# A change to a kernel

A Trainium2 kernel in raw Bass. Each change is traced through the code before it is run; then its result is given, and at the end why.

## The inputs

The reference program's inputs, by name, type and shape:

~~~text
x: float32 [128, 32, 256]
ctx_1024: float32 [128, 257, 256]
L0_xattn_Wq: float32 [256, 256]
L0_xattn_bq: float32 [256]
L0_xattn_Wk: float32 [256, 256]
L0_xattn_bk: float32 [256]
L0_xattn_Wv: float32 [256, 256]
L0_xattn_bv: float32 [256]
L0_xattn_Wo: float32 [256, 256]
L0_xattn_bo: float32 [256]
L0_attn_w_Q: float32 [256, 256]
L0_attn_w_K: float32 [256, 256]
L0_attn_w_V: float32 [256, 256]
L0_ffn_router_w: float32 [8, 256]
L0_ffn_w_gate: float32 [8, 512, 256]
L0_ffn_w_up: float32 [8, 512, 256]
L0_ffn_w_down: float32 [8, 256, 512]
L1_xattn_Wq: float32 [256, 256]
L1_xattn_Wo: float32 [256, 256]
L1_attn_W_qkv: float32 [256, 3072]
L1_attn_W_out: float32 [1024, 256]
L1_ffn_weight: float32 [256, 256]
~~~

## The kernel

This version passes the check below. Parts that the changes do not touch are left out, as marked.

~~~python
from contextlib import ExitStack
import numpy as np
import concourse.bass as bass
from concourse import mybir
F32 = mybir.dt.float32
F32R = mybir.dt.float32r
BF16 = mybir.dt.bfloat16
U32 = mybir.dt.uint32
I32 = mybir.dt.int32
ALU = mybir.AluOpType
ACT = mybir.ActivationFunctionType
AX_X = mybir.AxisListType.X
P = 128
B, T, D = 128, 32, 256
S = 257
# ... lines 16 to 19 left out
G = B * T // P
GPS = 4
# ... lines 22 to 27 left out
HG = 4
# ... lines 29 to 33 left out
CHUNK, ROUTE_STEPS = 16, 12
# ... lines 35 to 50 left out
    def at(self, *event):
        assert self.events[self.raised] == event, (self.name, self.events[self.raised], event)
        self.raised += 1
        return self.sem, self.by
class Engine:
    def __init__(self, do):
        self.do, self.seen = do, {}
    def wait_ge(self, count, *event):
        value = count.value[event]
        if self.seen.get(count.name, 0) < value:
            self.do.wait_ge(count.sem, value)
            self.seen[count.name] = value
class Ring:
    def __init__(self, tiles):
        self.tiles, self.n, self.emptied, self.holds = tiles, 0, [None] * len(tiles), {}
    def take(self, what, count, *event):
        slot = self.n % len(self.tiles)
        self.n += 1
        before, self.emptied[slot] = self.emptied[slot], (count, *event)
        self.holds[what] = self.tiles[slot]
        return self.tiles[slot], before
    def __getitem__(self, what):
        return self.holds[what]
class NormSignals:
    def __init__(self, count, name, tags):
        on_act = [t for t in tags if t in ("s0", "moe")]
        self.stats, self.aggr = (count(f"{name}_{n}", grid(tags, range(SG), range(GPS))) for n in ("stats", "aggr"))
        self.var, self.rstd, self.xn = (count(f"{name}_{n}", grid(tags, range(SG))) for n in ("var", "rstd", "xn"))
        self.mean, self.shift = (count(f"{name}_{n}", grid(on_act, range(SG))) for n in ("mean", "shift"))
        self.T = count(f"{name}_T", grid(tags, range(SG), range(KD)))
class Signals:
    def __init__(self, nc, stack):
# ... lines 83 to 92 left out
        for tag, names in (("x0", "kvqo"), ("s0", "qkv"), ("moe", ("router",)), ("x1", "qo"),
                           ("s1", ("qkv0", "qkv1", "qkv2", "out"))):
            for n in names:
                self.w_in[tag, n] = count(f"w_in_{tag}_{n}", [(i,) for i in range(pieces_of(tag, n))], 16)
        pieces = [(tag, n, i) for tag, n in self.w_in if n not in ("o", "router") and tag != "s0" for i in range(pieces_of(tag, n))]
# ... lines 98 to 116 left out
        self.t_xT, self.s_x0 = count("t_xT", grid(s, k)), count("s_x0", grid(g))
# ... lines 118 to 120 left out
        self.s_v = count("s_v", grid(("s1",), g, half))
# ... lines 122 to 128 left out
        self.plan = count("plan", [*grid(("scan",), range(6)), ("place",), ("tiles",), *grid(("ends",), range(4)), *grid((
            "all_places", "at_own", "slot", "tile_f", "tile", "row", "passed", "owner", "w_at", "over", "pair", "second",
# ... lines 131 to 141 left out
        self.r_qkv_ps = count("r_qkv_ps", [(n, i, c) for n in g for i, c in ((0, 0), (0, 1), (1, 0), (1, 1), (2, 0), (2, 1))])
# ... lines 143 to 147 left out
        self.bit_w_in, self.bit_w, self.bit_sum = count("bit_w_in", [()], 16), count("bit_w", grid(range(6))), count("bit_sum", [()])
# ... lines 149 to 177 left out
class Weight(Split):
    def __init__(self, nc, stack, s, tag, name, dram, stages):
        shape = list(dram.shape)
        super().__init__(nc, stack, f"w_{name}_{tag}", [P, int(np.prod(shape[1:]))])
# ... lines 182 to 184 left out
    def load(self, sp):
        for i, stage in enumerate(self.stages):
            sp.do.dma_start(stage[:, 0:self.columns], self.dram[:, i * self.columns:(i + 1) * self.columns]).then_inc(
                *self.s.w_in[self.tag, self.name].at(i))
    def split_hi(self, act):
        for i, stage in enumerate(self.stages):
            c = slice(i * self.columns, (i + 1) * self.columns)
            act.wait_ge(self.s.w_in[self.tag, self.name], len(self.stages) - 1)
            act.do.activation(self.hi[:, c], stage[:, 0:self.columns], ACT.Copy).then_inc(*self.s.w_hi.at(self.tag, self.name, i))
    def split_lo(self, dve):
        for i, stage in enumerate(self.stages):
            c = slice(i * self.columns, (i + 1) * self.columns)
            dve.wait_ge(self.s.w_in[self.tag, self.name], len(self.stages) - 1)
            dve.wait_ge(self.s.w_hi, self.tag, self.name, i)
            dve.do.tensor_tensor(self.lo[:, c], stage[:, 0:self.columns], self.hi[:, c].bitcast(F32), ALU.subtract).then_inc(
                *self.s.w_lo.at(self.tag, self.name, i))
# ... lines 201 to 206 left out
class LayerNorm:
    def __init__(self, nc, stack, s, tag, X, consts, dest, buffers=1, on_act=False):
        self.s, self.tag, self.X, self.consts, self.dest = s, tag, X, consts, dest
        self.c, self.on_act = s.norms[tag], on_act
        t = lambda n, shape: stack.enter_context(nc.sbuf_tensor(f"ln_{n}_{tag}", shape, F32))
# ... lines 212 to 219 left out
    def take_stats(self, dve, i, j):
        c, tag = self.c, self.tag
        dve.do.bn_stats(self.stats[:, j, :], self.X[:, GPS * i + j, :]).then_inc(*c.stats.at(tag, i, j))
        dve.wait_ge(c.stats, tag, i, j)
        dve.do.bn_aggr(self.mv[:, j, :], self.stats[:, j, :]).then_inc(*c.aggr.at(tag, i, j))
        if j == GPS - 1:
            dve.wait_ge(c.aggr, tag, i, j)
            if self.on_act and i:
                dve.wait_ge(c.shift, tag, i - 1)
            dve.do.tensor_scalar(self.var[:, :], self.mv[:, :, 1], LN_EPS, None, ALU.add).then_inc(*c.var.at(tag, i))
            if self.on_act:
                dve.do.tensor_scalar(self.minus_mean[:, :], self.mv[:, :, 0], -1.0, None, ALU.mult).then_inc(*c.mean.at(tag, i))
    def root(self, pool, i):
        c, tag = self.c, self.tag
        pool.wait_ge(c.var, tag, i)
        if self.on_act and i:
            pool.wait_ge(c.xn, tag, i - 1)
        pool.do.tensor_tensor(self.rstd[:, :], self.var[:, :], self.consts["minus_half"][:, :], ALU.pow).then_inc(*c.rstd.at(tag, i))
        if self.on_act:
            pool.wait_ge(c.rstd, tag, i)
            pool.wait_ge(c.mean, tag, i)
            pool.do.tensor_tensor(self.shift[:, :], self.minus_mean[:, :], self.rstd[:, :], ALU.mult).then_inc(*c.shift.at(tag, i))
    def scale(self, dve, i):
        c, tag = self.c, self.tag
        dve.wait_ge(c.rstd, tag, i)
        if i >= len(self.xn):
            dve.wait_ge(c.T, tag, i - len(self.xn), KD - 1)
        for j in range(GPS):
            ins = dve.do.tensor_scalar(self.rows(i)[:, j, :], self.X[:, GPS * i + j, :], self.mv[:, j, 0:1],
                                       self.rstd[:, j:j + 1], ALU.subtract, ALU.mult)
        ins.then_inc(*c.xn.at(tag, i))
    def scale_on_act(self, act, i):
        c, tag = self.c, self.tag
        act.wait_ge(c.shift, tag, i)
        if i >= len(self.xn):
            act.wait_ge(c.T, tag, i - len(self.xn), KD - 1)
        for j in range(GPS):
            ins = act.do.activation(self.rows(i)[:, j, :], self.X[:, GPS * i + j, :], ACT.Identity, bias=self.shift[:, j:j + 1],
                                    scale=self.rstd[:, j:j + 1])
        ins.then_inc(*c.xn.at(tag, i))
# ... lines 260 to 266 left out
    def turn(self, pe, i, k, ring):
        bank, emptied = ring.take(("xT", i, k), self.s.xT_lo, self.tag, i, k)
        self.turn_to(pe, i, k, bank, emptied)
    def at(self, t, i, k):
        return t[:, k, :] if t.shape[2] == GPS * P else t[:, k, i * GPS * P:(i + 1) * GPS * P]
# ... lines 272 to 284 left out
class CrossAttention:
    def __init__(self, nc, stack, s, tag, X, ctx, consts, mats, biases, first, share=None, y_out=None):
        self.s, self.tag, self.X, self.ctx, self.consts, self.biases, self.first = s, tag, X, ctx, consts, biases, first
        self.share, self.y_out = share, y_out
        def sb(name, shape, dt=F32):
            return stack.enter_context(nc.sbuf_tensor(f"{name}_{tag}", shape, dt))
        def split(name, shape):
            return Split(nc, stack, f"{name}_{tag}", shape)
        self.xT = split("xT", [P, KD, GPS * P])
        self.ln = LayerNorm(nc, stack, s, tag, X, consts, self.xT)
# ... lines 295 to 314 left out
        self.v_out = [nc.dram_tensor(f"v_out{i}_{tag}", (P, HG * SB * (XD + 1)), F32, kind="Internal").ap()
                      for i in range(4)] if self.v_is_k else None
        self.y_in = sb("y_in", [P, 2, GPS, D]) if y_out is not None else None
        self.ps = stack.enter_context(nc.psum_tensor(f"ps_score_{tag}", [P, HG, 512], F32))
        self.banks = Ring([stack.enter_context(nc.psum_tensor(f"ps_{i}_{tag}", [P, 512], F32)) for i in range(3)])
        self.ps_v = stack.enter_context(nc.psum_tensor(f"ps_v_{tag}", [P, 2, HG, XD + 1], F32))
    def sync(self, sp):
# ... lines 322 to 360 left out
        for n in self.of_ctx:
            self.w[n].load(sp)
        load_ctx(0)
        if self.first:
            load_constants, load_x = self.first
            load_constants(sp)
            self.w["q"].load(sp)
# ... lines 368 to 388 left out
    def tensor(self, pe):
        s, tag, w, banks = self.s, self.tag, self.w, self.banks
        def project_q(n, m):
            bank, emptied = banks.take(("q", n, m), s.q, tag, n, m, 1)
# ... lines 393 to 398 left out
        def project_k(b, m):
            bank, emptied = banks.take(("k", b, m), s.k, tag, b, m)
# ... lines 401 to 409 left out
        def project_v(b, j):
            bank, emptied = banks.take(("v", b, j), s.v, tag, b, j)
# ... lines 412 to 441 left out
        def turn_weighed(p):
            bank, emptied = banks.take(("weighed", p), s.attn, tag, p)
# ... lines 444 to 447 left out
        def project_out(a):
            out = [banks.take(("o", 2 * a + c), s.x_out, tag, 2 * a + c) for c in range(2)]
# ... lines 450 to 454 left out
            for r in range(HG):
                for c, (bank, _) in enumerate(out):
# ... lines 457 to 493 left out
    def scalar(self, act):
        s, tag, banks = self.s, self.tag, self.banks
        def q(n, m):
# ... lines 497 to 501 left out
            for x in range(2):
                act.do.activation(self.q[n % 2][:, m, :, x, :], banks["q", n, m][:, :].rearrange("p (s q) -> p s q", q=T),
                                  ACT.Identity, bias=self.bq[:, m, x:x + 1] if self.biases else 0.0,
                                  scale=self.consts["pair_scale"][:, x:x + 1]).then_inc(*s.q.at(tag, n, m, x))
# ... lines 506 to 532 left out
        for n in self.of_ctx:
            self.w[n].split_hi(act)
        for b in range(2):
            ctx_hi(b)
        for n in self.of_x:
            self.w[n].split_hi(act)
# ... lines 539 to 559 left out
    def vector(self, dve):
        s, tag, banks = self.s, self.tag, self.banks
        def find_max(b, half):
# ... lines 563 to 566 left out
            dve.do.tensor_reduce(self.neg_max[b % 2][:, r], self.ps[:, r, 0:S], AX_X, ALU.max, negate=True).then_inc(
# ... lines 568 to 599 left out
        def keep_attn(p):
# ... lines 601 to 605 left out
            if self.biases:
                dve.do.tensor_tensor(out, src, self.biases["v"][:, :].unsqueeze(2).to_broadcast([P, HG, T]), ALU.add).then_inc(
# ... lines 608 to 610 left out
        def add_out(g):
            dve.wait_ge(s.o_ps, tag, g // 2)
            dve.do.tensor_tensor(self.X[:, g, :], self.X[:, g, :], banks["o", g][:, 0:D], ALU.add).then_inc(*s.x_out.at(tag, g))
# ... lines 614 to 624 left out
        for n in self.of_ctx:
            self.w[n].split_lo(dve)
# ... lines 627 to 633 left out
        if self.y_in:
            dve.wait_ge(s.y_in, 0, 1)
            for n in range(2):
                for j in range(GPS):
                    ins = dve.do.scalar_tensor_tensor(out=self.X[:, j, :], in0=self.y_in[:, n, j, :], scalar=self.share[:, n, j:j + 1],
                                                      in1=self.X[:, j, :], op0=ALU.mult, op1=ALU.add)
                ins.then_inc(*s.y_first.at(n))
                dve.wait_ge(s.y_first, n)
        for j in range(GPS):
            self.ln.take_stats(dve, 0, j)
        for n in self.of_x:
            self.w[n].split_lo(dve)
        dve.wait_ge(s.pad, tag)
        turn_v(0)
        self.ln.scale(dve, 0)
# ... lines 649 to 653 left out
        for i in range(B + self.lag + 4):
            n, j = i // BPS + 1, i % BPS
            a, rest = divmod(i - self.lag - 10, BPS // 2)
            if not rest and a >= 0:
                add_out(2 * a)
                add_out(2 * a + 1)
# ... lines 660 to 675 left out
            if n < SG and j in (5, 6):
# ... lines 677 to 679 left out
                for half in range(GPS // 2):
                    self.ln.take_stats(dve, n, (j - 5) * (GPS // 2) + half)
            if n < SG and j == 7:
                self.ln.scale(dve, n)
    def gpsimd(self, pool):
# ... lines 685 to 693 left out
        def add_y(i, step):
# ... lines 695 to 700 left out
            else:
# ... lines 702 to 704 left out
                pool.do.tensor_tensor(self.X[:, g, :], self.X[:, g, :], y, ALU.add).then_inc(*(s.y_added if n else s.y_half).at(i))
# ... lines 706 to 711 left out
        self.ln.root(pool, 0)
        ctx_lo(2)
        for i in range(B + self.lag + 4):
# ... lines 715 to 717 left out
            if n < SG and j == 6:
                self.ln.root(pool, n)
# ... lines 720 to 724 left out
            if self.biases and not rest and a >= 0:
                for g in (2 * a, 2 * a + 1):
                    pool.wait_ge(s.x_out, tag, g)
                    pool.do.tensor_tensor(self.X[:, g, :], self.X[:, g, :], self.biases["o"][:, :], ALU.add).then_inc(
# ... lines 729 to 734 left out
class SelfSoftmax:
    def __init__(self, s, tag, order, tiles, score, scale, bound):
        self.s, self.tag, self.order, self.t, self.score, self.scale, self.bound = s, tag, order, tiles, score, scale, bound
# ... lines 738 to 741 left out
    def scores(self, pe, g, q_k):
        s, tag, R = self.s, self.tag, self.order.R
        if g:
            if self.bound is None:
# ... lines 746 to 753 left out
    def exponent(self, act, g):
        s, tag, e = self.s, self.tag, g % 2
        act.wait_ge(s.s_shift, tag, g)
        act.do.activation(self.t["prob"][e][:, :], self.t["shifted"][e][:, :], ACT.Exp,
                          scale=self.scale if self.bound is None else 1.0).then_inc(*s.s_exp.at(tag, g))
    def softmax(self, dve, g):
# ... lines 760 to 767 left out
        if self.bound is not None:
            for r in range(R):
                ins = dve.do.scalar_tensor_tensor(out=self.cell(t["shifted"][e][:, :])[:, r], in0=self.score[:, r], scalar=self.scale,
# ... lines 771 to 774 left out
        dve.do.tensor_reduce(self.stat(t["neg_max"][e][:, :]), src, AX_X, ALU.max, negate=True).then_inc(*s.s_max.at(tag, g))
        dve.wait_ge(s.s_max, tag, g)
        dve.do.tensor_tensor(self.cell(t["shifted"][e][:, :]), src,
                             self.stat(t["neg_max"][e][:, :]).unsqueeze(3).to_broadcast([P, R, NH, T]), ALU.add).then_inc(
# ... lines 779 to 783 left out
        dve.do.tensor_reduce(t["sums"][e][:, :], t["prob"][e][:, :].rearrange("p (h q) -> p h q", q=T), AX_X, ALU.add).then_inc(
# ... lines 785 to 790 left out
    def weigh(self, pe, g, out, v, dv):
        s, tag, probT = self.s, self.tag, self.t["probT"][g % 2]
        pe.wait_ge(s.s_probT, tag, g)
        for h in range(H):
            c0 = self.order.column[h]
            for b in range(BPG):
                rows = slice(b * T, (b + 1) * T)
                ins = pe.do.matmul(out[rows, h, :], probT[rows, c0:c0 + T], v[rows, h * dv:(h + 1) * dv], start=True, stop=True)
        ins.then_inc(*s.s_pv.at(tag, g))
# ... lines 800 to 809 left out
        at, self.free = self.free, self.free + -(-int(np.prod(shape[1:])) * 4 // 32) * 32
        assert self.free <= self.end
        return self.nc.alloc_sbuf_tensor_at(name, shape, F32, offset=at)
class SelfAttention0:
    def __init__(self, nc, stack, s, X, consts, mats, w):
# ... lines 815 to 817 left out
        self.ln = LayerNorm(nc, stack, s, "s0", X, consts, None, 2, on_act=True)
# ... lines 819 to 827 left out
        self.add = [sb(f"add{i}", [P, D]) for i in range(2)]
# ... lines 829 to 832 left out
    def load(self, sp):
        for n in "qkv":
            sp.do.dma_start(self.w[n][:, :, :], self.mats[n]).then_inc(*self.s.w_in["s0", n].at(0))
# ... lines 836 to 846 left out
    def turn(self, pe, i, k, banks):
        bank, emptied = banks.take(("xT", i, k), self.s.t_xT, i, k)
# ... lines 849 to 854 left out
    def project(self, pe, i, name, m, banks):
        bank, emptied = banks.take((name, i, m), self.s.t_kept[name], "s0", i, m)
# ... lines 857 to 863 left out
    def keep_q(self, act, i, m, banks):
# ... lines 865 to 868 left out
        for x in range(2):
            ins = act.do.activation(self.q[i % 2][:, m, :, x, :], banks["q", i, m][:, :].rearrange("p (n q) -> p n q", q=T), ACT.Copy,
                                    scale=self.consts["pair_scale"][:, x:x + 1])
# ... lines 872 to 900 left out
    def find_max(self, dve, g):
# ... lines 902 to 904 left out
        dve.do.tensor_reduce(self.neg_max[e][:, :, :], src, AX_X, ALU.max, negate=True).then_inc(*s.s_max.at("s0", g))
# ... lines 906 to 908 left out
        dve.do.tensor_tensor(self.shifted[e][:, :, :, :], src, self.neg_max[e][:, :, :].unsqueeze(3).to_broadcast([P, HG, BPG, T]),
                             ALU.add).then_inc(*s.s_shift.at("s0", g))
# ... lines 911 to 923 left out
    def weigh(self, pe, g):
        s, i = self.s, g // GPS
        pe.wait_ge(s.t_v_placed[i % 2], i, HG - 1)
        pe.wait_ge(s.s_probT, "s0", g)
        if g >= 2:
            pe.wait_ge(s.s_out, "s0", g - 2)
        out = self.weighed(g)
        for r in range(HG):
            for b in range(BPG):
                ins = pe.do.matmul(out[b * T:(b + 1) * T, r * HG:(r + 1) * HG, :], self.probT[g % 2][:, r, b, :],
                                   self.v_wide[i % 2][:, :, r, g % GPS * BPG + b, :], start=True, stop=True)
        ins.then_inc(*s.s_pv.at("s0", g))
    def normalise(self, dve, g):
        s, e, src = self.s, g % 2, self.weighed(g)
        dve.wait_ge(s.s_pv, "s0", g)
        dve.do.reciprocal(self.inv[e][:, :], src[:, :, XD]).then_inc(*s.s_inv.at("s0", g))
        if g >= 2:
            dve.wait_ge(s.s_x0, g - 2)
        dve.wait_ge(s.s_inv, "s0", g)
        dve.do.tensor_tensor(self.add[e][:, :].rearrange("p (h d) -> p h d", d=XD), src[:, :, 0:XD],
                             self.inv[e][:, :].unsqueeze(2).to_broadcast([P, H, XD]), ALU.mult).then_inc(*s.s_out.at("s0", g))
    def add_out(self, pool, g):
        pool.wait_ge(self.s.s_out, "s0", g)
        pool.do.tensor_tensor(self.X[:, g, :], self.X[:, g, :], self.add[g % 2][:, :], ALU.add).then_inc(*self.s.s_x0.at(g))
class Router:
    def __init__(self, nc, stack, s, X, consts, mats, kept, xn_out):
# ... lines 950 to 952 left out
        self.router = sb("router", [P, KD, E])
        self.ln = LayerNorm(nc, stack, s, "moe", X, consts, None, 2, on_act=True)
# ... lines 955 to 958 left out
    def load(self, sp):
        sp.do.dma_start(self.router[:, :, :], self.mats["router"]).then_inc(*self.s.w_in["moe", "router"].at(0))
# ... lines 961 to 964 left out
    def scale(self, act, i):
        if i >= 2:
            act.wait_ge(self.s.xn_left[i % 2], i - 2)
        self.ln.scale_on_act(act, i)
    def turn(self, pe, i, k, banks):
        bank, emptied = banks.take(("rows", i, k), self.s.m_xT, i, k)
# ... lines 971 to 976 left out
    def logits(self, pe, i, banks):
        s = self.s
        bank, emptied = banks.take(("logit", i), s.route, i, 1)
        pe.wait_ge(s.m_xT, i, KD - 1)
        pe.wait_ge(s.w_in["moe", "router"], 0)
        if emptied:
            pe.wait_ge(*emptied)
        for j in range(GPS):
            for k in range(KD):
                ins = pe.do.matmul(bank[:, j * E:(j + 1) * E], self.xT[i % 2][:, k, j * P:(j + 1) * P], self.router[:, k, :],
# ... lines 987 to 991 left out
    def shift(self, dve, i, banks):
# ... lines 993 to 995 left out
        dve.do.tensor_reduce(self.stat[:, 0, :], logit, AX_X, ALU.max, negate=True).then_inc(*s.route.at(i, 0))
        dve.wait_ge(s.route, i, 0)
        dve.do.tensor_tensor(self.logit[:, :, :], logit, self.stat[:, 0, :].unsqueeze(2).to_broadcast([P, GPS, E]), ALU.add).then_inc(
            *s.route.at(i, 1))
    def choose(self, dve, i):
        s, hot, both, share = self.s, self.kept.hot, self.kept.both, self.kept.share
# ... lines 1002 to 1004 left out
        dve.do.tensor_reduce(self.stat[:, 1, :], self.prob[:, :, :], AX_X, ALU.add).then_inc(*s.route.at(i, 2))
# ... lines 1006 to 1017 left out
        dve.do.tensor_tensor(self.stat[:, 2, :], self.top[:, :, 0], self.top[:, :, 1], ALU.add).then_inc(*s.route.at(i, 7))
# ... lines 1019 to 1031 left out
        dve.do.tensor_tensor(both[:, g, :], hot[:, 0, g, :], hot[:, 1, g, :], ALU.add).then_inc(*s.route.at(i, 11))
# ... lines 1033 to 1035 left out
        self.hot, self.both, self.share = keep("hot", [P, 2, G, E]), keep("both", [P, G, E]), keep("share", [P, 2, G])
class SelfAndRouter:
    def __init__(self, nc, stack, s, X, consts, mats, routed, w, xn_out):
        self.s, self.experts, self.w = s, mats["experts"], w
        self.self = SelfAttention0(nc, stack, s, X, consts, mats, w)
        self.router = Router(nc, stack, s, X, consts, mats, routed, xn_out)
        self.banks = Ring([stack.enter_context(nc.psum_tensor(f"ps_{i}_s0", [P, 512], F32)) for i in range(2)])
# ... lines 1043 to 1050 left out
    def sync(self, sp):
        a, router = self.self, self.router
        a.load(sp)
        router.load(sp)
        a.place_v(sp, 0)
        for g, now, j, after, rows, routed in self.steps():
            i = g // GPS
            if j == 3:
                if after is not None:
                    a.place_v(sp, after)
                if rows is not None:
                    router.leave_rows(sp, rows)
                if i < E_FIRST:
                    sp.do.dma_start(self.w.tile[:, i * W_EXPERT:(i + 1) * W_EXPERT], self.experts[i]).then_inc(*self.s.e_in.at(i))
        for i in range(2):
            sp.wait_ge(self.s.xn_left[i], SG - 2 + i)
    def tensor(self, pe):
        a, router, banks = self.self, self.router, self.banks
        for k in range(KD):
            a.turn(pe, 0, k, banks)
        for name in "qkv":
            for m in range(KD):
                a.project(pe, 0, name, m, banks)
# ... lines 1074 to 1079 stand in the diff
            if j == 0 and after is not None:
                for k in range(KD):
                    a.turn(pe, after, k, banks)
            if j == 1 and routed is not None:
                router.logits(pe, routed, banks)
# ... lines 1085 to 1102 stand in the diff
            if j == 0:
                if routed is not None:
                    for k in range(KD):
                        router.keep_turned(act, routed, k, banks)
                if after is not None:
                    for k in range(KD):
# ... lines 1109 to 1131 stand in the diff
            if j == 1 and routed is not None:
                router.shift(dve, routed, banks)
# ... lines 1134 to 1143 stand in the diff
                for m in range(KD):
# ... lines 1145 to 1163 stand in the diff
class Experts:
    def __init__(self, nc, stack, s, consts, mats, routed, w, xn_out, y_out):
        self.nc, self.s, self.consts, self.mats, self.hot, self.both = nc, s, consts, mats, routed.hot, routed.both
        self.xn_out, self.y_out = xn_out, y_out
        def sb(name, shape, dt=F32):
            return stack.enter_context(nc.sbuf_tensor(f"{name}_moe", shape, dt))
        def ps(name):
            return stack.enter_context(nc.psum_tensor(f"ps_{name}_moe", [P, 512], F32))
        self.w = w.tile
        self.scan = [sb(f"scan{i}", [P, 2 * G, E]) for i in range(2)]
        self.ends = [sb(f"ends{i}", [P, 2 * E]) for i in range(2)]
        self.place, self.at_own = sb("place", [P, G, E]), sb("at_own", [P, 2, G, E])
        self.slot, self.tile, self.tile_f, self.row = sb("slot", [P, 2 * G]), sb("tile", [P, 2 * G], BF16), sb("tile_f", [P, 2 * G]), sb("row", [P, 2 * G], BF16)
# ... lines 1177 to 1190 left out
        self.banks = Ring([ps(str(i)) for i in range(4)])
# ... lines 1192 to 1195 left out
    def tensor(self, pe):
        s, banks = self.s, self.banks
        def count():
            both = self.both[:, :, :].rearrange("p g e -> p (g e)")
            for what, table, taken in (("before", "below", (s.plan, "place")), ("all", "ones", (s.plan, "scan", 0))):
                bank, emptied = banks.take(what, *taken)
# ... lines 1202 to 1205 left out
        def code():
            bank, emptied = banks.take("coded", s.plan, "pair")
# ... lines 1208 to 1219 left out
        def turn_x(t):
            bank, emptied = banks.take(("x", t), s.x_inT, t)
# ... lines 1222 to 1236 left out
        def turn_hid(t):
            bank, emptied = banks.take(("hid", t), s.hidT, t)
# ... lines 1239 to 1244 left out
        def down(t, base):
            bank, emptied = banks.take(("y", t), s.y, t)
# ... lines 1247 to 1253 left out
        def expert_of(t):
            return self.nc.values_load(self.w_at[0:1, t:t + 1], engines=[mybir.EngineType.PE], min_val=0,
                                       max_val=(E - 1) * W_EXPERT, skip_runtime_bounds_check_because=
                                       "it is the number of experts whose tiles have all passed, at most E - 1, times W_EXPERT")
# ... lines 1258 to 1274 left out
    def scalar(self, act):
        s, banks = self.s, self.banks
# ... lines 1277 to 1282 left out
        for c in range(2 * G // CHUNK):
# ... lines 1284 to 1286 left out
            for j in range(CHUNK):
                ins = act.do.activation(self.coded[c % 2][:, j, 1, :], self.tile_hot[c % 2][:, j, :], ACT.Copy,
                                        scale=float(2 * G - c * CHUNK - j))
# ... lines 1290 to 1303 left out
    def vector(self, dve):
        s, banks = self.s, self.banks
        def prefix(tiles, size, shift, n, *name):
# ... lines 1307 to 1309 left out
            dve.do.tensor_tensor(at(out[0], now), at(out[1], now), at(out[1], moved), ALU.add).then_inc(*s.plan.at(*name))
            dve.wait_ge(s.plan, *name)
        def plan():
# ... lines 1313 to 1319 left out
            dve.do.tensor_tensor(self.place[:, :, :], banks["before"][:, 0:G * E].rearrange("p (g e) -> p g e", e=E),
                                 total[:, G - 1:2 * G - 1, :], ALU.add).then_inc(*s.plan.at("place"))
            dve.do.tensor_scalar(self.ends[1][:, E:], total[:, 2 * G - 1, :], 1.0 / P, (P / 2 - 0.5) / P, ALU.mult, ALU.add).then_inc(
                *s.plan.at("tiles"))
            dve.wait_ge(s.plan, "tiles")
            dve.do.tensor_scalar(self.ends[0][:, E:], self.ends[1][:, E:], ROUND, ROUND, ALU.add, ALU.subtract).then_inc(
# ... lines 1326 to 1330 left out
            dve.do.scalar_tensor_tensor(out=self.place[:, :, :], in0=ends[:, E - 1:2 * E - 1].unsqueeze(1).to_broadcast([P, G, E]),
                                        scalar=float(P), in1=self.place[:, :, :], op0=ALU.mult, op1=ALU.add).then_inc(
# ... lines 1333 to 1338 left out
            dve.do.tensor_reduce(self.slot[:, :], self.at_own[:, :, :, :].rearrange("p n g e -> p (n g) e"), AX_X, ALU.add).then_inc(
# ... lines 1340 to 1344 left out
            dve.do.tensor_scalar(self.tile[:, :], self.tile_f[:, :], ROUND, ROUND, ALU.add, ALU.subtract).then_inc(*s.plan.at("tile"))
            dve.wait_ge(s.plan, "tile")
            dve.do.scalar_tensor_tensor(out=self.row[:, :], in0=self.tile[:, :], scalar=-float(P), in1=self.slot[:, :], op0=ALU.mult,
                                        op1=ALU.add).then_inc(*s.plan.at("row"))
        def plan_experts():
# ... lines 1350 to 1353 left out
            dve.do.tensor_reduce(self.owner[:, :], self.passed[:, :, :], AX_X, ALU.add).then_inc(*s.plan.at("owner"))
# ... lines 1355 to 1357 left out
        def code(c):
# ... lines 1359 to 1365 left out
            dve.do.tensor_tensor(self.row_hot[c % 2][:, :, :], self.numbers[:, :].unsqueeze(1).to_broadcast(rows),
                                 self.row[:, n].unsqueeze(2).to_broadcast(rows), ALU.is_equal).then_inc(*s.row_hot.at(c))
# ... lines 1368 to 1370 left out
        def decode():
            code = banks["coded"]
            dve.wait_ge(s.decoded, 2 * G // CHUNK - 1)
            dve.do.tensor_scalar(self.over[:, :], code[:, N_TILES:2 * N_TILES], -float(P), float(2 * B * T + P - 1), ALU.mult,
                                 ALU.add).then_inc(*s.plan.at("over"))
# ... lines 1376 to 1381 left out
            dve.do.tensor_tensor(self.from_token[:, :], self.pair[:, :], self.over[:, :], ALU.add).then_inc(*s.plan.at("from_token"))
# ... lines 1383 to 1394 left out
        dve.wait_ge(s.plan, "row")
# ... lines 1396 to 1432 left out
class BitLinear:
    def __init__(self, nc, stack, s, X, consts, weight, banks, out):
        self.s, self.X, self.consts, self.weight, self.banks, self.out = s, X, consts, weight, banks, out
        def sb(name, shape, dt=F32):
            return stack.enter_context(nc.sbuf_tensor(f"{name}_bit", shape, dt))
        self.w32 = sb("w32", [P, KD * D])
        self.row = sb("row", [P, 1])
        self.wscale, self.inv_scale = sb("scale", [P, 1]), sb("inv_scale", [P, 1])
        self.wq = sb("wq", [P, KD * D], BF16)
        self.stats, self.mv = sb("stats", [P, G, 6]), sb("mv", [P, G, 2])
        self.var, self.rstd, self.top, self.inv, self.back = (sb(n, [P, G]) for n in ("var", "rstd", "top", "inv", "back"))
        self.xn = [sb(f"xn{i}", [P, GPS, D]) for i in range(2)]
        self.zT = [sb(f"zT{i}", [P, D], BF16) for i in range(3)]
    def load(self, sp):
        sp.do.dma_start(self.w32[:, :], self.weight.rearrange("p a b -> p (a b)")).then_inc(*self.s.bit_w_in.at())
    def store(self, sp, i):
# ... lines 1449 to 1461 stand in the diff
        dve.wait_ge(s.bit_w, 1)
        dve.do.reciprocal(self.inv_scale[:, :], self.wscale[:, :]).then_inc(*s.bit_w.at(2))
        dve.wait_ge(s.bit_w, 2)
        dve.do.tensor_scalar(w32[:, :], w32[:, :], self.inv_scale[:, 0:1], ROUND, ALU.mult, ALU.add).then_inc(*s.bit_w.at(3))
        dve.wait_ge(s.bit_w, 3)
        dve.do.tensor_scalar(w32[:, :], w32[:, :], ROUND, 1.0, ALU.subtract, ALU.min).then_inc(*s.bit_w.at(4))
        dve.wait_ge(s.bit_w, 4)
        dve.do.tensor_scalar(self.wq[:, :], w32[:, :], -1.0, None, ALU.max).then_inc(*s.bit_w.at(5))
    def take_stats(self, dve, g):
        s = self.s
        dve.wait_ge(s.s_x1, g)
        dve.do.bn_stats(self.stats[:, g, :], self.X[:, g, :]).then_inc(*s.bit_stats.at(g))
        dve.wait_ge(s.bit_stats, g)
        dve.do.bn_aggr(self.mv[:, g, :], self.stats[:, g, :]).then_inc(*s.bit_aggr.at(g))
        if g % GPS == GPS - 1:
            sg = slice(g - GPS + 1, g + 1)
            dve.wait_ge(s.bit_aggr, g)
            dve.do.tensor_scalar(self.var[:, sg], self.mv[:, sg, 1], LN_EPS, None, ALU.add).then_inc(*s.bit_var.at(g // GPS))
    def root(self, pool, i):
        sg = slice(i * GPS, (i + 1) * GPS)
        pool.wait_ge(self.s.bit_var, i)
        pool.do.tensor_tensor(self.rstd[:, sg], self.var[:, sg], self.consts["minus_half"][:, :], ALU.pow).then_inc(
            *self.s.bit_rstd.at(i))
    def quantise(self, dve, i):
# ... lines 1486 to 1494 left out
        dve.do.tensor_reduce(self.top[:, sg], xn[:, :, :], AX_X, ALU.max, apply_absolute_value=True).then_inc(*s.bit_top.at(i))
        dve.wait_ge(s.bit_top, i)
        dve.do.tensor_scalar(self.top[:, sg], self.top[:, sg], 1e-8, None, ALU.add).then_inc(*s.bit_a.at(i))
# ... lines 1498 to 1501 left out
    def round_z(self, dve, i):
# ... lines 1503 to 1511 left out
        dve.do.tensor_scalar(xn[:, :, :], xn[:, :, :], ROUND, ROUND, ALU.add, ALU.subtract).then_inc(*s.bit_z.at(i))
    def turn(self, pe, g):
        bank, emptied = self.banks.take(("z", g), self.s.bit_zT, g)
# ... lines 1515 to 1526 left out
    def product(self, pe, g):
        bank, emptied = self.banks.take(("bit_y", g), self.s.bit_x, g)
        pe.wait_ge(self.s.bit_zT, g)
        pe.wait_ge(self.s.bit_w, 5)
# ... lines 1531 to 1536 left out
    def add(self, dve, g):
        dve.wait_ge(self.s.bit_y_ps, g)
        dve.wait_ge(self.s.bit_back, g // GPS)
        dve.do.scalar_tensor_tensor(out=self.X[:, g, :], in0=self.banks["bit_y", g][:, 0:D], scalar=self.back[:, g:g + 1],
                                    in1=self.X[:, g, :], op0=ALU.mult, op1=ALU.add).then_inc(*self.s.bit_x.at(g))
class SelfAttention1:
    def __init__(self, nc, stack, s, X, consts, mats, out):
        self.s, self.X, self.consts = s, X, consts
        tag = self.tag = "s1"
        def sb(name, shape, dt=F32):
            return stack.enter_context(nc.sbuf_tensor(f"{name}_{tag}", shape, dt))
        self.xT = [Split(nc, stack, f"xT{i}_{tag}", [P, KD, GPS * P]) for i in range(2)]
        self.ln = LayerNorm(nc, stack, s, tag, X, consts, None)
# ... lines 1550 to 1562 left out
        self.banks = Ring([stack.enter_context(nc.psum_tensor(f"ps_{i}_{tag}", [P, 512], F32)) for i in range(4)])
# ... lines 1564 to 1566 left out
        self.bit = BitLinear(nc, stack, s, X, consts, mats["bit"], self.banks, out)
        flat = lambda a: a[:, :, :].rearrange("p a b -> p (a b)")
        self.wqkv = [Weight(nc, stack, s, tag, f"qkv{i}", mats["qkv"][i], m)
                     for i, m in enumerate(([flat(a) for a in self.qT], [flat(a) for a in self.kT], self.v))]
        self.wout = Weight(nc, stack, s, tag, "out", mats["out"], [flat(a) for a in self.bit.xn])
    def turns(self, g, i, c):
        return (g * 4 + i * 2 + c) % 2
    def turn_before(self, g, i, c):
        n = g * 4 + i * 2 + c - 2
        return (n // 4, n // 2 % 2, n % 2) if n >= 0 else None
    def steps(self):
        for g in range(G + 2 + 2 * GPS):
# ... lines 1579 to 1587 stand in the diff
    def tensor(self, pe):
        s, tag, banks, ident = self.s, self.tag, self.banks, self.consts["ident"]
        def project(g, i, c):
            n, j = g // GPS, g % GPS
            if i == 2:
                bank, emptied = banks.take(("qkv", g, i, c), s.s_v, tag, g, c)
            else:
                bank, emptied = banks.take(("qkv", g, i, c), s.r_swap, g, i, c)
            self.ln.await_turned(pe, n)
            if emptied:
                pe.wait_ge(*emptied)
            self.wqkv[i].await_split(pe)
            split_product(pe, bank[:, :], lambda k: self.xT[n % 2].pair(lambda a: a[:, k, j * P:(j + 1) * P]),
                          lambda k: self.wqkv[i].part(k, c * 512, (c + 1) * 512), KD).then_inc(*s.r_qkv_ps.at(g, i, c))
        def turn(g, i, c):
            bank, emptied = banks.take(("rot", g, i, c), s.r_qkT, g, i, c)
# ... lines 1604 to 1613 left out
        def turn_out(g, c):
            bank, emptied = banks.take(("attn", g, c), s.a_lo, g, c)
            pe.wait_ge(s.s_out, tag, g)
            if emptied:
                pe.wait_ge(*emptied)
            for n in range(4):
                ins = pe.do.transpose(bank[:, n * P:(n + 1) * P], self.attn[:, c * 512 + n * P:c * 512 + (n + 1) * P], ident[:, :])
            ins.then_inc(*s.a_T.at(g, c))
        def project_out(g):
            bank, emptied = banks.take(("o", g), s.s_x1, g)
            pe.wait_ge(s.a_hi, g, self.NB - 1)
            pe.wait_ge(s.a_lo, g, self.NB - 1)
            if emptied:
                pe.wait_ge(*emptied)
# ... lines 1628 to 1637 stand in the diff
            if out:
                turn_out(g - 2, 0)
            if now:
                project(g, 1, 0)
                project(g, 1, 1)
            if out:
                turn_out(g - 2, 1)
            if now:
                turn(g, 0, 0)
                turn(g, 0, 1)
            if before:
                pe.wait_ge(s.r_qkT, g - 1, 1, self.NB - 1)
# ... lines 1650 to 1661 left out
            if 0 <= last < G:
                self.bit.turn(pe, last)
            if before:
# ... lines 1665 to 1667 left out
                self.soft.weigh(pe, g - 1, self.out, self.v[(g - 1) % 2], D1)
            if 0 <= last < G:
                self.bit.product(pe, last)
    def scalar(self, act):
        s, tag, banks = self.s, self.tag, self.banks
# ... lines 1673 to 1681 left out
            act.do.activation(self.v[g % 2][:, c * 512:(c + 1) * 512], banks["qkv", g, 2, c][:, :], ACT.Copy).then_inc(
                *s.s_v.at(tag, g, c))
        def keep_turned(g, i, c):
            act.wait_ge(s.r_T, g, i, c)
            if g >= 2:
                act.wait_ge(s.s_score, tag, g - 2)
            act.do.activation((self.qT, self.kT)[i][g % 2][:, 4 * c:4 * c + 4, :],
                              banks["rot", g, i, c][:, :].rearrange("p (n q) -> p n q", q=P), ACT.Copy).then_inc(*s.r_qkT.at(g, i, c))
        def attn_hi(g, c):
            act.wait_ge(s.a_T, g, c)
            if g:
                act.wait_ge(s.a_o_ps, g - 1)
# ... lines 1694 to 1702 stand in the diff
            if now:
                keep_turned(g, 0, 0)
                keep_turned(g, 0, 1)
            if before:
                self.soft.exponent(act, g - 1)
            if now:
                keep_v(g, 0)
                keep_turned(g, 1, 0)
            if n < SG and j == 3:
                prepare(n)
            if now:
                keep_turned(g, 1, 1)
                keep_v(g, 1)
            if 0 <= last < G:
                self.bit.keep_turned(act, last)
    def vector(self, dve):
        s, tag, banks = self.s, self.tag, self.banks
# ... lines 1720 to 1730 left out
                dve.wait_ge(s.r_rot, *old)
            dve.do.tensor_tensor(self.turned[e][:, :, :], b3, cos, ALU.mult).then_inc(*s.r_turned.at(g, i, c))
            for a in range(2):
                sin = self.consts["sin"][:, a::2].unsqueeze(1).to_broadcast([P, self.HB, D1 // 2])
                ins = dve.do.tensor_tensor(self.swapped[e][:, :, a::2], b3[:, :, 1 - a::2], sin, ALU.mult)
            ins.then_inc(*s.r_swap.at(g, i, c))
        def attn_lo(g, c):
            dve.wait_ge(s.a_T, g, c)
            if g:
                dve.wait_ge(s.a_o_ps, g - 1)
            dve.wait_ge(s.a_hi, g, c)
# ... lines 1742 to 1759 stand in the diff
                rotate(g, 1, 0)
                rotate(g, 1, 1)
            if out:
                attn_lo(g - 2, 1)
            if before:
                self.soft.softmax(dve, g - 1)
            if out:
                dve.wait_ge(s.a_o_ps, g - 2)
                dve.do.tensor_tensor(self.X[:, g - 2, :], self.X[:, g - 2, :], banks["o", g - 2][:, 0:D], ALU.add).then_inc(
                    *s.s_x1.at(g - 2))
            if n < SG and j == 3:
                prepare(n)
            if n < SG and j == 1:
                for i in range(GPS):
                    self.ln.take_stats(dve, n, i)
            if n < SG and j == 2:
                self.ln.scale(dve, n)
            if 0 <= g - 3 < G:
                self.bit.take_stats(dve, g - 3)
            if 0 <= done < SG:
                if jd == 1:
                    self.bit.quantise(dve, done)
                if jd == 2:
                    self.bit.round_z(dve, done)
# ... lines 1784 to 1791 left out
            if 0 <= last < G:
                self.bit.add(dve, last)
    def gpsimd(self, pool):
        s = self.s
        def rotate(g, i, c):
# ... lines 1797 to 1801 left out
            pool.do.tensor_tensor(self.rot[e][:, :, :], self.turned[e][:, :, :], self.swapped[e][:, :, :], ALU.add).then_inc(
                *s.r_rot.at(g, i, c))
        self.ln.root(pool, 0)
        for g, now, before, out, n, j, done, jd, last in self.steps():
# ... lines 1806 to 1809 left out
            if n < SG and j == 1:
                self.ln.root(pool, n)
            if 0 <= g - 3 < G and (g - 3) % GPS == GPS - 1:
                self.bit.root(pool, (g - 3) // GPS)
def build(nc, a, out):
    with ExitStack() as stack:
# ... lines 1816 to 1818 left out
        X = sb("X", [P, G, D])
# ... lines 1820 to 1825 left out
        pe, dve, act, pool, sp = Engine(nc.tensor), Engine(nc.vector), Engine(nc.scalar), Engine(nc.gpsimd), Engine(nc.sync)
# ... lines 1827 to 1834 left out
        def run(stage):
            with nc.Block() as block:
                @block.tensor
                def _(eng):
# ... lines 1839 to 1841 left out
                def _(eng):
# ... lines 1843 to 1845 left out
                def _(eng):
# ... lines 1847 to 1849 left out
                def _(eng):
# ... lines 1851 to 1853 left out
                def _(eng):
# ... lines 1855 to 1859 left out
        with ExitStack() as both:
            w = ExpertWeights(nc, both)
            with ExitStack() as own:
                mats = {**{n: a["s0_" + n] for n in "qkv"}, "router": a["moe_router"], "experts": a["moe_experts"]}
# ... lines 1864 to 1869 left out
        with ExitStack() as own:
            run(SelfAttention1(nc, own, s, X, consts, {"qkv": a["s1_qkv"], "out": a["s1_out"], "bit": a["bit_weight"]}, out))
def tables():
    rows = np.arange(P)
# ... lines 1874 to 1894 left out
def lay_out(i):
# ... lines 1896 to 1899 left out
    piece, row = np.arange(KD)[:, None], np.arange(P)[None, :]
    qk = columns(8 * piece + 2 * (row // T) + row // XD % 2, row % XD)
    self_qk = columns(4 * (row // T) + 2 * piece + row // XD % 2, row % XD)
    self_v = columns(4 * (2 * piece + row % T // XD) + row // T, row % XD)
    v = columns(8 * (row // 64) + 2 * (2 * piece + row % T // XD) + row // T % 2, row % XD)
    r, row = np.arange(HG)[None, :], np.arange(P)[:, None]
    group = row % 64 // XD
    o = columns(8 * (group // 2) + 2 * r + group % 2, row % XD)
# ... lines 1908 to 1934 left out
    rows = r.results[0]["out"].transpose(1, 0, 2).reshape(B, T, D)
    return rows[np.argsort(BATCHES)]
~~~

## The check

Each version is built for the chip and then run in the instruction-level simulator with its race detector on. The run must end, and the outputs must be finite and agree with the reference within bounds. A version can fail by a data race, a semaphore race, a deadlock, NaN or inf, wrong values, a read of memory that it has not written, or a refusal by the build. The simulator fills memory that was never written with NaN and refuses most reads of bytes that still belong to an earlier tile. The race detector takes semaphore waits and drains, with what follows from them, as order. Queue order serves between TensorE's matmuls and transposes, except in the row-tile case below; on another engine it does not order a compute instruction's write after an earlier compute instruction's read, whatever the distance. It also counts as data races, when nothing orders them, two engines on one PSUM bank and 32-partition quadrant, reads included; two matmuls from different row tiles of one tiling mode into one bank and quadrant; and two Pool instructions in which different Q7 cores both read or both write the same 16 partitions, the cores being counted from each operand's start partition. A wait on an engine's compute instruction covers its earlier compute instructions. Most reads of SBUF or PSUM bytes last written under another tensor's name are refused, padding included.

## Change 1, to the kernel above

~~~diff
--- before.py
+++ after.py
@@ -1074,6 +1074,8 @@
         for g, now, j, after, rows, routed in self.steps():
             if now is not None:
                 a.scores(pe, g)
+            if g == G:
+                a.weigh(pe, G - 1)
             if j == 0 and routed is not None:
                 for k in range(KD):
                     router.turn(pe, routed, k, banks)
@@ -1085,18 +1087,18 @@
             if j >= 1 and after is not None:
                 for m in range(KD):
                     a.project(pe, after, "qkv"[j - 1], m, banks)
-            if 1 <= g <= G:
+            if 1 <= g < G:
                 a.weigh(pe, g - 1)
     def scalar(self, act):
         a, router, banks = self.self, self.router, self.banks
         a.ln.scale_on_act(act, 0)
         for k in range(KD):
             a.keep_turned(act, 0, k, banks)
+        a.ln.scale_on_act(act, 1)
         for m in range(KD):
             a.keep_q(act, 0, m, banks)
         for m in range(KD):
             a.keep_k(act, 0, m, banks)
-        a.ln.scale_on_act(act, 1)
         for g, now, j, after, rows, routed in self.steps():
             if now is not None:
                 a.exponent(act, g)
@@ -1109,23 +1111,28 @@
                         a.keep_turned(act, after, k, banks)
             if j == 1 and routed is not None:
                 router.exponent(act, routed)
+            if g == G + 1:
+                router.scale(act, rows)
             if j in (1, 2) and after is not None:
                 for m in range(KD):
                     (a.keep_q, a.keep_k)[j - 1](act, after, m, banks)
             if j == 2 and after is not None and after + 1 < SG:
                 a.ln.scale_on_act(act, after + 1)
-            if j == 3 and rows is not None:
+            if j == 3 and g < G and rows is not None:
                 router.scale(act, rows)
     def vector(self, dve):
         a, router, banks = self.self, self.router, self.banks
-        for j in range(GPS):
-            a.ln.take_stats(dve, 0, j)
+        def take_rows(i):
+            dve.wait_ge(self.s.s_x0, i * GPS + GPS - 1)
+            for n in range(GPS):
+                router.ln.take_stats(dve, i, n)
+        for i in range(2):
+            for j in range(GPS):
+                a.ln.take_stats(dve, i, j)
         for t in a.v:
             ins = dve.do.memset(t[:, :, :, XD:XD + 1], 1.0)
         for m in range(KD):
             a.turn_v(dve, 0, m, banks)
-        for j in range(GPS):
-            a.ln.take_stats(dve, 1, j)
         for g, now, j, after, rows, routed in self.steps():
             if now is not None:
                 a.find_max(dve, g)
@@ -1134,10 +1141,8 @@
             if j == 1 and after is not None and after + 1 < SG:
                 for n in range(GPS):
                     a.ln.take_stats(dve, after + 1, n)
-            if j == 2 and rows is not None:
-                dve.wait_ge(self.s.s_x0, rows * GPS + GPS - 1)
-                for n in range(GPS):
-                    router.ln.take_stats(dve, rows, n)
+            if j == 2 and g < G and rows is not None:
+                take_rows(rows)
             if j == 2 and routed is not None:
                 router.choose(dve, routed)
             if j == 3 and after is not None:
@@ -1145,19 +1150,24 @@
                     a.turn_v(dve, after, m, banks)
             if now is not None:
                 a.turn_prob(dve, g)
-            if 2 <= g < G + 2:
+            if 2 <= g <= G:
                 a.normalise(dve, g - 2)
+            if g == G:
+                a.normalise(dve, G - 1)
+                take_rows(rows)
     def gpsimd(self, pool):
         a, router = self.self, self.router
-        a.ln.root(pool, 0)
+        for i in range(2):
+            a.ln.root(pool, i)
         for t in a.v_wide:
             ins = pool.do.memset(t[:, :, :, :, :], 0.0)
         ins.then_inc(*self.s.v_zero.at("s0"))
-        a.ln.root(pool, 1)
         for g, now, j, after, rows, routed in self.steps():
-            if 2 <= g < G + 2:
+            if 2 <= g <= G:
                 a.add_out(pool, g - 2)
-            if j == 2 and rows is not None:
+            if g == G:
+                a.add_out(pool, G - 1)
+            if rows is not None and j == (2 if g < G else 0):
                 router.ln.root(pool, rows)
             if j == 1 and after is not None and after + 1 < SG:
                 a.ln.root(pool, after + 1)
@@ -1449,13 +1459,16 @@
         sp.wait_ge(self.s.bit_x, i * GPS + GPS - 1)
         sp.do.dma_start(self.out[:, i * GPS:(i + 1) * GPS, :], self.X[:, i * GPS:(i + 1) * GPS, :]).then_inc(*self.s.stored.at(i))
     def sum_weight(self, pe):
-        bank, _ = self.banks.take("bit_w", self.s.bit_w, 1)
+        bank, emptied = self.banks.take("bit_w", self.s.bit_w, 1)
         pe.wait_ge(self.s.bit_w, 0)
+        if emptied:
+            pe.wait_ge(*emptied)
         pe.do.matmul(bank[:, 0:1], self.consts["ones"][:, :], self.row[:, :], start=True, stop=True).then_inc(*self.s.bit_sum.at())
+    def sum_rows(self, dve):
+        dve.wait_ge(self.s.bit_w_in)
+        dve.do.tensor_reduce(self.row[:, :], self.w32[:, :], AX_X, ALU.add, apply_absolute_value=True).then_inc(*self.s.bit_w.at(0))
     def quantise_weight(self, dve):
         s, w32 = self.s, self.w32
-        dve.wait_ge(s.bit_w_in)
-        dve.do.tensor_reduce(self.row[:, :], w32[:, :], AX_X, ALU.add, apply_absolute_value=True).then_inc(*s.bit_w.at(0))
         dve.wait_ge(s.bit_sum)
         dve.do.tensor_scalar(self.wscale[:, :], self.banks["bit_w"][:, 0:1], 1.0 / (D * D), 1e-8, ALU.mult, ALU.add).then_inc(
             *s.bit_w.at(1))
@@ -1579,9 +1592,9 @@
             done, j = divmod(g - GPS - 2, GPS)
             yield g, g < G, 1 <= g <= G, 2 <= g < G + 2, g // GPS + 1, g % GPS, done, j, g - GPS - 5
     def sync(self, sp):
-        self.bit.load(sp)
         for w in (*self.wqkv, self.wout):
             w.load(sp)
+        self.bit.load(sp)
         for i in range(SG):
             self.bit.store(sp, i)
         sp.wait_ge(self.s.stored, SG - 1)
@@ -1628,10 +1641,11 @@
             self.wout.await_split(pe)
             split_product(pe, bank[:, 0:D], lambda k: self.attnT.pair(lambda a: a[:, k * P:(k + 1) * P]),
                           lambda k: self.wout.part(k, 0, D), F1 // P).then_inc(*s.a_o_ps.at(g))
-        self.bit.sum_weight(pe)
         for k in range(KD):
             self.ln.turn(pe, 0, k, banks)
         for g, now, before, out, n, j, done, jd, last in self.steps():
+            if g == 2:
+                self.bit.sum_weight(pe)
             if now:
                 project(g, 0, 0)
                 project(g, 0, 1)
@@ -1694,9 +1708,11 @@
             act.do.activation(self.attnT.hi[:, c * 512:(c + 1) * 512], banks["attn", g, c][:, :], ACT.Copy).then_inc(*s.a_hi.at(g, c))
         self.wqkv[0].split_hi(act)
         prepare(0)
-        for w in (*self.wqkv[1:], self.wout):
+        for w in self.wqkv[1:]:
             w.split_hi(act)
         for g, now, before, out, n, j, done, jd, last in self.steps():
+            if g == 1:
+                self.wout.split_hi(act)
             if out:
                 attn_hi(g - 2, 0)
                 attn_hi(g - 2, 1)
@@ -1742,18 +1758,23 @@
             at = slice(c * 512, (c + 1) * 512)
             dve.do.tensor_tensor(self.attnT.lo[:, at], banks["attn", g, c][:, :], self.attnT.hi[:, at].bitcast(F32),
                                  ALU.subtract).then_inc(*s.a_lo.at(g, c))
-        self.bit.quantise_weight(dve)
         for j in range(GPS):
             self.ln.take_stats(dve, 0, j)
         self.ln.scale(dve, 0)
         self.wqkv[0].split_lo(dve)
         prepare(0)
-        for w in (*self.wqkv[1:], self.wout):
-            w.split_lo(dve)
+        self.wqkv[1].split_lo(dve)
         for g, now, before, out, n, j, done, jd, last in self.steps():
+            if g == 1:
+                self.wout.split_lo(dve)
+                self.bit.sum_rows(dve)
+            if g == 2:
+                self.bit.quantise_weight(dve)
             if now:
                 rotate(g, 0, 0)
                 rotate(g, 0, 1)
+            if g == 0:
+                self.wqkv[2].split_lo(dve)
             if out:
                 attn_lo(g - 2, 0)
             if now:
~~~

### Trace

1. The hunks, in order.
 - s0 `tensor`: `weigh(G - 1)` moves from the end of step g=32 to its start.
 - s0 `scalar`: `scale_on_act(act, 1)` moves ahead of `keep_q`/`keep_k`; `router.scale` of the last rows moves to g=33.
 - s0 `vector`: statistics of groups 0 and 1 run back to back (tiles `stats`, `mv`, `var`, `minus_mean`); both last normalises and `take_rows(rows)` fall in g=32.
 - s0 `gpsimd`: `root(0)`, `root(1)`, then the `v_wide` memset; `add_out(31)` and the last router root fall in g=32.
 - `BitLinear`: `sum_weight` honours `emptied`; `sum_rows` is split from `quantise_weight`.
 - s1 `sync`: `bit.load` goes last.
 - s1 `tensor`: `sum_weight` moves to g=2, which changes the order in the four-bank ring.
 - s1 `scalar`/`vector`: the `wout` split moves to g=1, the `qkv[2]` low split into g=0, the bit work to g=1 and g=2.

2. Statistics of groups 0 and 1. `bn_stats` of (1,0) rewrites `stats[:, 0, :]`, last read by `bn_aggr` (0,0). VectorE queue order does not order a write after a read. At (0,3) the code has `dve.wait_ge(c.aggr, tag, i, j)`, and that covers all four aggregates. Next, does `bn_aggr` (1,0) overwrite `mv[:, 0, :]` while `var(0)` and `mean(0)` still read it? Before it stands `dve.wait_ge(c.stats, tag, i, j)` for (1,0), a later VectorE instruction than both readers, so the wait covers them. The removed distance through `turn_v` is not needed.

3. `var(1)` and `minus_mean(1)` overwrite tiles that Pool reads for group 0. `if self.on_act and i: dve.wait_ge(c.shift, tag, i - 1)` waits for `shift(0)`, the last Pool reader. Can that cycle? Pool's `root(0)` needs only `var(0)` and `mean(0)`, both raised already. `root(1)` waits `var(1)` and `xn(0)`; ACT's `scale_on_act(0)` needs only `shift(0)`. The memset follows, and VectorE waits for nothing after it here. `v_zero` is late but nothing shown in `root` depends on it. `rstd(1)` is written after `xn(0)`, which follows `shift(0)`, so both Pool's and ACT's reads of `rstd` and `shift` are over. Closed.

4. ACT: `scale_on_act(0)`, two `keep_turned`, `scale_on_act(1)`, `keep_q`. It waits on `shift(1)`, made by Pool from `var(1)`. Neither needs `keep_q`. Group 1 writes the second of two row buffers (`buffers` is 2), so no earlier reader exists. PE may stall on its two banks until `keep_q`, but nothing upstream of `shift(1)` needs PE. The `xn` events still rise 0, 1.

5. The s0 tail, G=32. PE g=31 ends with `weigh(30)`; g=32 starts with `weigh(31)`. It waits `s_probT` 31 (VectorE `turn_prob` in step 31), `s_out` 29 (VectorE step 31) and the placed v of group 7. None of these needs PE step 32. `s_pv` order is 30, 31. The body of `weighed` is left out; the overlap of `weigh(31)` with the read of 30 is already possible in the normal step pattern, and reuse at distance two is guarded by `s_out` g-2.

6. VectorE g=32: `normalise(30)`, `normalise(31)`. `inv[1]` was read by the multiply of 29. The reciprocal of 31 waits `s_pv` 31, which PE raised after waiting `s_out` 29, so the read is over. `add[1]` waits `s_x0` 29. Pool does `add_out(29)` in step 31. For 30, `s_x0` 28 came in step 30. Events `s_inv` and `s_out` rise in order, and each is raised once: `2 <= g <= G` ends at 30 and the extra call gives 31.

7. `take_rows` at g=32. The generator's lines are left out; the uses (`s_x0` at rows*4+3, used when j is 2) fit rows = g//4 - 1, constant over the four steps, so 7 at g=32 and g=33 and None at g=36. It waits `s_x0` 31. Pool g=32 runs `add_out(30)`, `add_out(31)`, then `root(7)`, so VectorE's wait is met before Pool blocks on `var(7)`. `var(7)` waits router `shift(6)`, from g=30. `root(7)` waits `xn(6)`, from ACT at g=31. No cycle.

8. ACT g=33 `router.scale(7)`. It waits `xn_left[1]` for 5 (leave at sync step 27), `shift(7)`, and `T` of group 5 (PE turn at g=28). The buffer is free of both readers. `j == 3 and g < G` keeps rows 7 from being scaled twice. SP's leave at g=35 and PE's turn at g=36 come later. Does `choose(6)` at g=34 lose waits that the statistics gave? The last `choose`, at g=38, had no statistics before it either, but that only shows both placements occur; its own route waits are partly left out, and its scratch is separate from the layer-norm tiles.

9. s1 weight staging. Stages are `qT`, `kT`, `v` and `bit.xn`. VectorE now does qkv0, qkv1, then rotates (0,0), then qkv2, then out at g=1: `w_lo` order is unchanged, as is `w_hi` on ACT. Could `keep_v(0, c)` overwrite `v` before the late `split_lo` of qkv2 reads it? `keep_v` consumes bank `qkv, 0, 2, c`, whose product comes after `self.wqkv[i].await_split(pe)`. The body is left out, but PE reads `lo` there, and the last `lo` piece follows both stage reads. The ACT copy waits for that product, so the write is ordered.

10. Cycles at g=0 and g=1. VectorE's `rotate(0,0,c)` needs only projections with qkv0. PE's `project(0,1,c)` needs qkv1, split already. `project(0,2,c)` needs qkv2, split right after rotate (0,0). At g=1 VectorE waits `w_hi` of out, issued by ACT after its step 0. ACT step 0 needs rotates (0,0), (0,1) and PE's v product, and what these need of VectorE is done by the end of VectorE step 0. `project_out(0)` is at g=2, after both splits. Closed.

11. `bit.xn` is next written by `quantise(0)` at g=7. ACT's read of it is covered by VectorE's `w_hi` wait. VectorE's own read is earlier than `bit_var(0)`, which Pool waits for before raising `bit_rstd`. `quantise`'s first waits are left out, though it must consume `rstd`.

12. The bank ring. Let the last four takes of g=1 be a, b, c, d. At g=2 the takes are bit_w (waits a), project 0,0 (b), project 0,1 (c), turn_out 0 (d), project 1,0 (`bit_w` event 1). This is one slot tighter than before. Are b, c or d emptied only in step 2? ACT's `keep_turned(1,...)` and `keep_v(1,...)` and VectorE's rotates all stand in step 1, and the step-2 `attn_hi` stands behind them. `ln.turn` for n=1 belongs with `prepare` at j=3, not g=1. So all four empty without PE step 2.

13. `bit_w` event 1 is raised by VectorE at the start of its g=2, after `bit_sum`; PE raises that at the start of its own g=2, after `bit_w` 0 from VectorE g=1. The new `if emptied` wait keeps PE off a bank still being read. The Trainium skill, PSUM page, says engines sharing a bank and quadrant collide; here the matmul follows the old reader, and `project(2,1,0)` follows the VectorE read. Events 0 to 5 rise in order. `w32` is rewritten at event 3 after waiting event 2, which covers the reduce. `bit.load` merely arrives later, with its own wait; `product` waits event 5 and begins at g=5.

14. Weighing. No fault is found on the printed lines. The riskiest new access is the ring take of `bit_w` in mid-loop, closed by `if emptied: pe.wait_ge(*emptied)` and the step-1 evacuations; next is the back-to-back `mv` reuse, closed by the `c.stats` wait. What remains is the hidden step generator and hidden PE order. The forecast is that the version passes.

Verdict before the run: it passes the check (chance of passing: 88 in 100).

### Result

The version passed the check. It also gave the right result on a Trainium2 chip.

## Why change 1 passed

A near version failed with a data race:

~~~text
PsumBankConflict: PSUM bank conflict (core 0): PE WRITE(ps_2_s1) and the earlier Activation READ(ps_2_s1) both use PSUM bank 6, partitions 0-31, and nothing orders them: the earlier instruction is Activation instruction #2373 and engine PE is only synchronized with Activation instructions through #2372.
Prior Instruction I-48598 : ACT Activation wait:S[r_qkv_ps]>=11 out=[dt.float32@v1_s1_set:[[1024, 128], [1, 512]]] in=[dt.float32@ps_2_s1_set:[[512, 128], [1, 512]], 0, 1, 0] func=ActivationFunctionType.Copy  update:S[s_v]++1
[cut]
~~~

From that version to this one:

~~~diff
--- before.py
+++ after.py
@@ -1460,6 +1460,8 @@
         sp.do.dma_start(self.out[:, i * GPS:(i + 1) * GPS, :], self.X[:, i * GPS:(i + 1) * GPS, :]).then_inc(*self.s.stored.at(i))
     def sum_weight(self, pe):
-        bank, _ = self.banks.take("bit_w", self.s.bit_w, 1)
+        bank, emptied = self.banks.take("bit_w", self.s.bit_w, 1)
         pe.wait_ge(self.s.bit_w, 0)
+        if emptied:
+            pe.wait_ge(*emptied)
         pe.do.matmul(bank[:, 0:1], self.consts["ones"][:, :], self.row[:, :], start=True, stop=True).then_inc(*self.s.bit_sum.at())
     def sum_rows(self, dve):
~~~

The delicate place is `sum_weight`. In the kernel before, it ran ahead of every other take of the s1 ring, on a bank with no earlier holder, so `bank, _` lost nothing. Now it runs at `if g == 2:`. Two `self.ln.turn` takes, then ten takes in each of g=0 and g=1 (six projections, four turns), make 22, so `bit_w` gets slot 22 mod 4 = 2. The order inside g=1 is partly left out, but the message fits it: `ps_2_s1`, read into `v1_s1` under `S[r_qkv_ps]>=11`, which is event (1, 2, 0).

The near version discarded `emptied`. Its PE waited only for `bit_w` 0, a VectorE event, and its knowledge of ACT stopped at #2372, while the read of the bank was #2373. The message names only a PE write; the `bit_w` matmul is the likely one, since restoring its wait is the whole difference. `if emptied:` with `pe.wait_ge(*emptied)` now waits for `s_v` of (1, 0), raised by that very ACT copy.

The rule, one PSUM bank and quadrant for two engines only under order, stands in the message and the Trainium skill's PSUM page. No cycle arises: the copy belongs to ACT's step 1 and needs nothing from PE's step 2.

The trace in hindsight. The forecast was right. Steps 12 and 13 decided it: `bit_w (waits a)` and "keeps PE off a bank still being read" name the hazard that the near version met.

Step 13 is false in "begins at g=5": the last item yielded is `g - GPS - 5`, with GPS 4, so `product(0)` comes at g=9. The conclusion stands, with more room.

Steps 5, 7, 8, 9, 11 and 12 rested partly on left-out lines: the `weighed` body, the s0 step generator, `choose`, `await_split`, the first waits of `quantise`, and the take order in g=1. The pass settles the doubts about a cycle or an unordered access there in the simulator; the correct chip result is separate evidence.

To carry over. When a ring take moves from the first use of the ring into the loop, count the takes to find the slot's previous holder, and check that the returned `emptied` event is waited for before the write and can be raised without the waiting engine's later work.
